# A change to a kernel

A Trainium2 kernel in raw Bass. Each change is traced through the code before it is run; then its result is given, and at the end why.

## The inputs

From the reference program:

~~~python
kernel_name = 'mk_hybrid_d1_jaxref_r4_9f74d3'
~~~

The reference program's inputs, by name, type and shape:

~~~text
L0_attn_a_x: float32 [4, 1024, 256]
L0_attn_a_Wq: float32 [256, 256]
L0_attn_a_bq: float32 [256]
L0_attn_a_Wk: float32 [256, 256]
L0_attn_a_bk: float32 [256]
L0_attn_a_Wv: float32 [256, 256]
L0_attn_a_bv: float32 [256]
L0_attn_a_Wo: float32 [256, 256]
L0_attn_a_bo: float32 [256]
L0_attn_b_Wqkv: float32 [256, 768]
L0_attn_b_bqkv: float32 [768]
L0_attn_b_Wout: float32 [256, 256]
L0_attn_b_bout: float32 [256]
L0_ffn_router_w: float32 [16, 256]
L0_ffn_router_b: float32 [16]
L0_ffn_w1: float32 [16, 256, 1024]
L0_ffn_b1: float32 [16, 1024]
L0_ffn_w2: float32 [16, 1024, 256]
L0_ffn_b2: float32 [16, 256]
~~~

## The kernel

This version passes the check below. Parts that the changes do not touch are left out, as marked.

~~~python
from contextlib import ExitStack
import concourse.bass as bass
import numpy as np
from concourse import mybir
F32 = mybir.dt.float32
BF16 = mybir.dt.bfloat16
F32R = mybir.dt.float32r
I32 = mybir.dt.int32
ALU = mybir.AluOpType
ACT = mybir.ActivationFunctionType
AX_X = mybir.AxisListType.X
AX_XY = mybir.AxisListType.XY
P = 128
# ... lines 14 to 19 left out
C_KEEP = 536
C_STRICT = 568
# ... lines 22 to 28 stand in the diff
    col = np.arange(P)[None, :]
    c[:, C_IDENT:C_IDENT + P] = p == col
    c[:, C_CAUSAL:C_CAUSAL + P] = p <= col
    c[:, C_HEAD8:C_HEAD8 + 8] = p // 16 == np.arange(8)[None, :]
    c[:, C_BLOCK:C_BLOCK + 272] = p // 16 == (np.arange(272) // 17 % 8)[None, :]
    c[:, C_KEEP:C_KEEP + tiles] = (np.arange(tiles) + 1) % batch_tiles != 0
    c[:, C_STRICT:C_STRICT + P] = p < col
# ... lines 36 to 41 stand in the diff
    if isinstance(count, int) and count <= 0:
        return
    eng.wait_ge(sem, count)
def pipeline(eng, tiles, depth, turn_tiles, step, loop=True):
    def peeled(its):
        for it in its:
# ... lines 48 to 56 left out
class Buffers:
    def __init__(self, nc, stack):
        self.nc, self.stack = nc, stack
    def sb(self, name, shape, dt=F32):
        return self.stack.enter_context(self.nc.sbuf_tensor(name, shape, dt))
    def ps(self, name, shape=(P, 512), dt=F32):
        return self.stack.enter_context(self.nc.psum_tensor(name, list(shape), dt))
    def sem(self, name):
        return self.stack.enter_context(self.nc.semaphore(name))
class Shared:
    def __init__(self, buffers):
        self.buffers, self.made = buffers, {}
    def sem(self, name):
        if name not in self.made:
            self.made[name] = self.buffers.sem(name)
        return self.made[name]
def linear_attention(nc, core, x_in, wqkT, wvT, woT, bqk, bv, bo, rwT, rb):
    x, xn_all, cst, NT = core.x, core.xn, core.cst, core.NT
# ... lines 75 to 77 left out
    GT, NG = core.GT, NT // core.GT
    DONE = (GT - 1 + LE) % GT
    with ExitStack() as stack:
        B = Buffers(nc, stack)
# ... lines 82 to 91 left out
        stats = B.sb("a_stats", [P, 2, 6])
# ... lines 93 to 114 left out
        xr = B.sb("a_xr", [P, 2, 256])
        xrT = B.sb("a_xrT", [P, KD, P])
        b_t, b_qk, b_v, b_s0, b_s1, b_o, b_st, b_c = [core.bank[i] for i in range(8)]
        b_s = [b_s0, b_s1]
# ... lines 119 to 125 stand in the diff
        xln_ready = B.sem("a_xln_ready")
        xlnT_psum = B.sem("a_xlnT_psum")
        xlnT_ready = B.sem("a_xlnT_ready")
        qk_psum = B.sem("a_qk_psum")
        v_psum = B.sem("a_v_psum")
        er_ready = B.sem("a_er_ready")
        phi_ready = B.sem("a_phi_ready")
        v_ready = B.sem("a_v_ready")
# ... lines 134 to 148 left out
        oT_ready = B.sem("a_oT_ready")
        y_psum = B.sem("a_y_psum")
# ... lines 151 to 157 stand in the diff
        logits_read = B.sem("a_logits_read")
        ident = cst[:, C_IDENT:C_IDENT + P]
        N_LOADS = 9
        with nc.Block() as block:
            @block.sync
            def _(sp):
                def tokens(b):
                    sp.dma_start(x[:, 8 * b:8 * b + 8, :],
                                 x_in[1024 * b:1024 * b + 1024, :].rearrange("(t p) d -> p t d", p=P)).then_inc(x_here, 16)
                tokens(0)
                sp.dma_start(cst[:, :], core.cst_dram).then_inc(loaded, 16)
                for dst, src in ((wqk, wqkT), (wv, wvT), (wo, woT), (rw, rwT)):
                    sp.dma_start(dst[:, :, :], src.rearrange("(k p) n -> p k n", p=P)).then_inc(loaded, 16)
                sp.dma_start(bias_qk[:, :], bqk.rearrange("(g p) -> p g", p=P), allow_slow_non_contiguous=True).then_inc(loaded, 16)
                for dst, src, width in ((bias_v, bv, 256), (bias_o, bo, 256), (bias_r, rb, 16)):
                    sp.dma_start(dst[:, :], src[None, :].to_broadcast([P, width])).then_inc(loaded, 16)
                sp.wait_ge(x_here, 16)
                for b in range(1, 4):
                    tokens(b)
                load_w1(sp, core, *core.first_layer, 0, 0)
# ... lines 178 to 185 stand in the diff
                pool.memset(core.minus_half[:, :], -0.5).then_inc(made, 1)
                pool.memset(state[:, :, :], 0.0).then_inc(made, 1)
                pool.memset(vaug[:, :, :, :], 1.0).then_inc(made, 1)
                pool.wait_ge(made, 3)
                pool.wait_ge(loaded, 16 * N_LOADS)
                FROM = GT + DONE + 3
                def step(it, u, turn, live):
                    par = u % 2
                    if live(LX):
                        i = it
                        at_least(pool, ln_chain, 3 * i + 3)
                        pool.tensor_tensor(rstd[:, par:par + 1], mv[:, par, 1:2], core.minus_half[:, :], ALU.pow).then_inc(ln_rstd, 1)
# ... lines 198 to 204 stand in the diff
                        i = it - LA
                        q = (par + LA) % 2
# ... lines 207 to 214 left out
                    if live(LC):
                        i = it - LC
                        q = (par + LC) % 2
                        at_least(pool, x_chain, 5 * i + 5)
                        pool.tensor_tensor(rstd2[:, q:q + 1], mv2[:, q, 1:2], core.minus_half[:, :], ALU.pow).then_inc(r_rstd, 1)
                    if live(LC):
# ... lines 221 to 227 stand in the diff
                    routing.scatter(pool, i)
                for g in (NG - 2, NG - 1):
                    routing.wait_scattered(pool, g)
            @block.scalar
            def _(act):
                act.wait_ge(loaded, 16 * N_LOADS)
                def step(it, u, turn, live):
                    par = u % 2
                    if live(LA):
# ... lines 237 to 239 left out
                        act.activation(xlnT[:, q, :, :], b_t[:, 0:256].rearrange("p (k t) -> p k t", k=KD), ACT.Copy).then_inc(xlnT_ready, 1)
# ... lines 241 to 272 left out
            def _(pe):
# ... lines 274 to 388 left out
            def _(dve):
# ... lines 390 to 424 left out
                def step(it, u, turn, live):
# ... lines 426 to 511 left out
                    if live(LC):
# ... lines 513 to 516 left out
                        dve.tensor_scalar(xr[:, q, :], x[:, i, :], mv2[:, q, 0:1], rstd2[:, q:q + 1],
                                          ALU.subtract, ALU.mult).then_inc(xr_ready, 1)
# ... lines 519 to 522 left out
class Routing:
    CHOOSE = range(1, 13)
    TAKE_COUNTS = range(13, 15)
    PLACE = range(15, 33)
# ... lines 527 to 533 stand in the diff
        self.rest = B.sb(name + "r_rest", [P, GT, NE])
        self.hot = B.sb(name + "r_hot", [P, 2, GT, NE])
        self.hot_pad = B.sb(name + "r_hot_pad", [P, (2 * GT + 1) * NE], BF16)
        self.strict = B.sb(name + "r_strict", [P, P], BF16)
        self.ones = B.sb(name + "r_ones", [P, P], BF16)
        self.base = B.sb(name + "r_base", [P, NE])
        self.top = B.sb(name + "r_top", [P, 2, GT])
        self.which = B.sb(name + "r_which", [P, 2, GT])
        self.pos = B.sb(name + "r_pos", [P, 2, GT])
        self.kept = B.sb(name + "r_kept", [P, 2, GT])
        self.where = B.sb(name + "r_where", [P, 2, GT])
        self.gate = B.sb(name + "r_gate", [P, 2, GT])
        self.gap = B.sb(name + "r_gap", [P, 2, GT])
        self.total = B.sb(name + "r_total", [P, GT])
        self.scatter_at = B.sb(name + "r_scatter_at", [P, 2, NT], I32)
        sem = core.shared.sem
        self.chain = sem("r_chain")
# ... lines 551 to 557 stand in the diff
        dve.memset(self.ones[:, :], 1.0)
        dve.memset(self.hot_pad[:, :], 0.0)
        dve.memset(self.base[:, :], 0.0)
    def vector(self, dve, g, n, at=None):
        core = self.core
        NE, GT, NT, CAP = core.NE, core.GT, core.NT, core.CAP
# ... lines 564 to 569 stand in the diff
        pos, kept, gate, gap, total, where = self.pos, self.kept, self.gate, self.gap, self.total, self.where
        if n > 1:
            dve.wait_ge(self.chain, self.STEPS * (g + self.first) + n - 1)
# ... lines 573 to 603 left out
        elif n == 21:
            ins = dve.tensor_tensor(where[:, :, :], pos[:, :, :], trash, ALU.subtract)
        elif n == 22:
            ins = dve.tensor_tensor(where[:, :, :], where[:, :, :], kept[:, :, :], ALU.mult)
# ... lines 608 to 615 stand in the diff
        elif n == 26:
            ins = dve.reciprocal(gate[:, 0, :], total[:, :])
# ... lines 618 to 621 left out
        elif n == 29:
            ins = dve.tensor_tensor(total[:, :], gate[:, 0, :], gate[:, 1, :], ALU.add)
        elif n == 30:
            ins = dve.tensor_scalar(total[:, :], total[:, :], 1e-9, None, ALU.add)
# ... lines 626 to 632 stand in the diff
            dve.tensor_tensor(gap[:, 0, :], top[:, 1, :], top[:, 0, :], ALU.subtract).then_inc(self.chosen, 1)
    def exponentials(self, act, g):
        act.wait_ge(self.chosen, g + self.first + 1)
        act.activation(self.gap[:, 1, :], self.gap[:, 0, :], ACT.Exp).then_inc(self.exp_ready, 1)
    def count(self, pe, g, at):
        NE, GT = self.core.NE, self.core.GT
        width = NE * (GT + 1)
        pe.wait_ge(self.chosen, g + self.first + 1)
# ... lines 641 to 645 left out
    def wait_counts_taken(self, pe, g):
# ... lines 647 to 656 stand in the diff
def load_w1(sp, core, w1, b1, e, u):
    loaded = core.shared.sem("e_w1_loaded")
    sp.dma_start(core.w1b[:, :, :], w1[bass.ds(e, 1), :, :].rearrange("o (k p) f -> p (o k) f", p=P)).then_inc(loaded, 16)
    sp.dma_start(core.b1b[:, u, :], b1[bass.ds(e, 1), :, :].rearrange("o p c -> (o p) c")).then_inc(loaded, 16)
def load_w2(sp, core, w2, e):
    loaded = core.shared.sem("e_w2_loaded")
    sp.dma_start(core.w2b[:, :, :], w2[bass.ds(e, 1), :, :].rearrange("o (c p) d -> p (o c) d", p=P)).then_inc(loaded, 16)
def experts(nc, core, w1, b1, w2, b2, name, call):
    NE, CAP = core.NE, core.CAP
    D, F = w1.shape[1], w1.shape[2]
    KD, KF, TS = D // P, F // P, CAP // P
    HALF = CAP // 2
    LT, LM = 0, 1
    BEFORE = NE * call
    with ExitStack() as stack:
        B = Buffers(nc, stack)
        w1b, w2b, b1b = core.w1b, core.w2b, core.b1b
        w1_high = B.sb(name + "e_w1_high", [P, KD, F], F32R)
        w1_low = B.sb(name + "e_w1_low", [P, KD, F], F32R)
# ... lines 676 to 682 stand in the diff
        h = B.sb(name + "e_h", [P, RING, CAP])
# ... lines 684 to 690 stand in the diff
        tok_loaded = [core.shared.sem(f"e_tok_loaded{u}") for u in range(2)]
        w1_halved = core.shared.sem("e_w1_halved")
        w1_split = core.shared.sem("e_w1_split")
        w2_halved = core.shared.sem("e_w2_halved")
        w2_split = core.shared.sem("e_w2_split")
        tokT_psum = core.shared.sem("e_tokT_psum")
        tokT_chain = core.shared.sem("e_tokT_chain")
        tokT_ready = core.shared.sem("e_tokT_ready")
        h_psum = core.shared.sem("e_h_psum")
        h_made = core.shared.sem("e_h_made")
        h_high = core.shared.sem("e_h_high")
# ... lines 702 to 708 stand in the diff
        def turns(eng, depth, step):
            first = 4
            for it in range(first):
                step(it, it % 2, it // 2, lambda lag, it=it: 0 <= it - lag < NE)
            with eng.Fori(first // 2, NE // 2) as turn:
                for u in range(2):
                    step(2 * turn + u, u, turn, lambda lag: True)
            for it in range(NE, NE + depth):
                step(it, it % 2, it // 2, lambda lag, it=it: 0 <= it - lag < NE)
        with nc.Block() as block:
            @block.sync
            def _(sp):
                def step(it, u, turn, live):
# ... lines 722 to 728 stand in the diff
                        at_least(sp, y_ready, TS * (g - 1))
                        sp.dma_start(b2b[:, u, :], b2[bass.ds(e, 1), :].to_broadcast([P, D])).then_inc(b2_loaded[u], 16)
# ... lines 731 to 752 stand in the diff
                    b, runs = T_GROUPS[n]
                    if n == 0:
                        pe.wait_ge(tok_loaded[u], 16 * ((turn + BEFORE // 2) + 1))
# ... lines 756 to 806 left out
            def _(act):
                def step(it, u, turn, live):
                    if live(LM):
                        e, g, v = it - LM, it - LM + BEFORE, 1 - u
                        act.wait_ge(w2_loaded, 16 * (g + 1))
                        at_least(act, y_psum, TS * g)
                        act.activation(w2_high[:, :, :], w2b[:, :, :], ACT.Copy).then_inc(w2_halved, 1)
                        for c in range(KF + 1):
                            if c < KF:
                                act.wait_ge(h_psum, KF * g + c + 1)
                                at_least(act, h_split, KF * g + c - RING + 1)
                                act.activation(h[:, c % RING, :].rearrange("p (a b) -> p a b", a=2), psum[:, 2 * (c % 2):2 * (c % 2) + 2, 0:HALF],
                                               ACT.Gelu, bias=b1b[:, v, c:c + 1]).then_inc(h_made, 1)
                            if c >= 1:
                                act.wait_ge(h_made, KF * g + c)
                                act.activation(hT_high[:, c - 1, :], h[:, (c - 1) % RING, :], ACT.Copy).then_inc(h_high, 1)
                    if live(0):
                        e, g = it, it + BEFORE
                        act.wait_ge(w1_loaded, 32 * (g + 1))
                        at_least(act, h_psum, KF * g)
                        act.activation(w1_high[:, :, :], w1b[:, :, :], ACT.Copy).then_inc(w1_halved, 1)
                turns(act, 1, step)
            @block.vector
            def _(dve):
                def transposed(g, u, n):
                    b, runs = T_GROUPS[n]
                    dve.wait_ge(tokT_psum, 3 * g + n + 1)
                    k0, t0, m = runs[0]
                    if len(runs) == 1:
                        at, src = (slice(None), u, k0, slice(P * t0, P * (t0 + m))), bank[b][:, 0:P * m]
                    else:
                        at = (slice(None), u, slice(None), slice(P * t0, P * (t0 + m)))
                        src = bank[b][:, 0:KD * P * m].rearrange("p (k s) -> p k s", k=KD)
# ... lines 840 to 845 stand in the diff
                            transposed(it + BEFORE, u, n)
                    else:
                        e, g = it - LM, it - LM + BEFORE
                        for c in range(KF):
                            dve.wait_ge(h_high, KF * g + c + 1)
                            dve.tensor_tensor(hT_low[:, c, :], h[:, c % RING, :], hT_high[:, c, :].bitcast(F32), ALU.subtract).then_inc(h_split, 1)
                            if live(LT) and c in T_AFTER:
                                transposed(it + BEFORE, u, T_AFTER.index(c))
# ... lines 854 to 910 stand in the diff
    NB = NT // BT
# ... lines 912 to 914 left out
    with ExitStack() as stack:
        B = Buffers(nc, stack)
# ... lines 917 to 925 left out
        stats = B.sb("n_stats", [P, 6])
# ... lines 927 to 964 left out
        xr = B.sb("n_xr", [P, 2, 256])
# ... lines 966 to 979 stand in the diff
        X_PER, Y_PER = 1 + 3 * ITERS - 1, 1 + ITERS
# ... lines 981 to 984 left out
        def first(b):
# ... lines 986 to 992 stand in the diff
        def batches(eng, project, pairs, inverse, rows, loop=True):
            def tail(b, step):
                if not first(b + 1):
# ... lines 996 to 1037 left out
            for step in range(3):
                tail(NB - 1, step)
# ... lines 1040 to 1045 stand in the diff
                sp.dma_start(bias_v[:, :], bv[None, :].to_broadcast([P, 256])).then_inc(S["loaded"], 16)
                sp.dma_start(bias_o[:, :], bo[None, :].to_broadcast([P, 256])).then_inc(S["loaded"], 16)
# ... lines 1048 to 1056 stand in the diff
                pool.wait_ge(S["made"], 3)
                pool.memset(z_blk[TOP, :, 16:17], 1.0).then_inc(S["made"], 1)
                pool.memset(z_blk[LOW, :, 33:34], 1.0).then_inc(S["made"], 1)
                def project(b, t, stage):
# ... lines 1061 to 1068 stand in the diff
                        at_least(pool, S["s1_psum"], 2 * BT * b)
                        for k in range(KD):
# ... lines 1071 to 1074 left out
                def inverse(b, n, what, group):
# ... lines 1076 to 1078 left out
                def rows(b, step):
                    if 0 <= step - 2 < BT:
                        i = BT * b + step - 2
                        pool.wait_ge(S["x_chain"], 5 * i + 5)
                        pool.tensor_tensor(rstd2[:, :], mv2[:, 1:2], core.minus_half[:, :], ALU.pow).then_inc(S["r_rstd"], 1)
# ... lines 1084 to 1095 stand in the diff
                for g in (NB - 2, NB - 1):
                    routing.wait_scattered(pool, g)
            @block.scalar
            def _(act):
                act.wait_ge(S["loaded"], 16 * 8)
                act.wait_ge(S["made"], 5)
                def project(b, t, stage):
                    i = BT * b + t
                    if stage == "transpose":
                        act.wait_ge(S["xlnT_psum"], i + 1)
                        at_least(act, S["v_psum"], i - 1)
                        act.activation(xlnT[:, t % 2, :, :], bank[4][:, 0:256].rearrange("p (k t) -> p k t", k=KD), ACT.Copy).then_inc(S["xlnT_ready"], 1)
# ... lines 1108 to 1116 left out
                def pairs(b, step):
# ... lines 1118 to 1141 left out
                def inverse(b, n, what, group):
# ... lines 1143 to 1157 left out
                def rows(b, step):
# ... lines 1159 to 1183 left out
            def _(pe):
                pe.wait_ge(S["loaded"], 16 * 8)
                pe.wait_ge(S["made"], 5)
                def project(b, t, stage):
# ... lines 1188 to 1207 left out
                def pairs(b, step):
# ... lines 1209 to 1259 left out
                def inverse(b, n, what, group):
# ... lines 1261 to 1288 left out
                def rows(b, step):
# ... lines 1290 to 1346 left out
            def _(dve):
                dve.wait_ge(S["loaded"], 16 * 8)
                dve.wait_ge(S["made"], 5)
                routing.prepare(dve)
                def variance(src, st, m, chain, done):
                    dve.memset(tick[:, 0:1], 0.0)
                    dve.bn_stats(st, src).then_inc(chain, 1)
                    at_least(dve, chain, done + 1)
                    dve.memset(tick[:, 1:2], 0.0)
                    dve.bn_aggr(m, st).then_inc(chain, 1)
                    at_least(dve, chain, done + 2)
                    dve.tensor_scalar(m[:, 1:2], m[:, 1:2], LN_EPS, None, ALU.add).then_inc(chain, 1)
# ... lines 1359 to 1368 stand in the diff
                        dve.tensor_scalar(xln[:, u, :], x[:, i, :], mv[:, 0:1], rstd[:, :], ALU.subtract, ALU.mult).then_inc(S["xln_ready"], 1)
                    if stage == "v":
                        dve.wait_ge(S["v_psum"], i + 1)
                        if t == 0:
                            at_least(dve, S["b3_psum"], PR * b)
                        dve.tensor_tensor(v[:, t, :], bank[6][:, 0:256], bias_v[:, :], ALU.add).then_inc(S["v_ready"], 1)
                    if stage == "sums":
                        dve.wait_ge(S["qk_ready"], i + 1)
# ... lines 1377 to 1384 left out
                def pairs(b, step):
# ... lines 1386 to 1442 left out
                def inverse(b, n, what, group):
# ... lines 1444 to 1458 left out
                def rows(b, step):
# ... lines 1460 to 1477 left out
                        dve.tensor_tensor(x[:, i, :], x[:, i, :], bank[5][:, 256:512], ALU.add).then_inc(S["x_chain"], 1)
                        dve.wait_ge(S["x_chain"], 5 * i + 1)
                        dve.tensor_tensor(x[:, i, :], x[:, i, :], bias_o[:, :], ALU.add).then_inc(S["x_chain"], 1)
                        dve.wait_ge(S["x_chain"], 5 * i + 2)
                        variance(x[:, i, :], stats2[:, :], mv2[:, :], S["x_chain"], 5 * i + 2)
                    if 0 <= step - 1 < BT:
# ... lines 1484 to 1489 left out
                        dve.tensor_tensor(o[:, u, :].rearrange("p (h e) -> p h e", h=16), ops[:, :, 0:16],
                                          den[:, :].unsqueeze(2).to_broadcast([P, 16, 16]), ALU.mult).then_inc(S["o_ready"], 1)
                    if 0 <= step - 2 < BT:
# ... lines 1493 to 1496 left out
                        dve.tensor_scalar(xr[:, u, :], x[:, i, :], mv2[:, 0:1], rstd2[:, :], ALU.subtract, ALU.mult).then_inc(S["xr_ready"], 1)
                    if 0 <= step - 3 < BT:
# ... lines 1499 to 1505 stand in the diff
class Core:
    pass
def build_program(nc, a, out):
    with ExitStack() as stack:
        B = Buffers(nc, stack)
        core = Core()
        core.NT, core.NE, core.CAP, core.GT = 32, 16, 640, 8
        slots, spare = core.NE * core.CAP, 2 * core.NT * P
        core.x = B.sb("x_tokens", [P, core.NT, 256])
# ... lines 1515 to 1526 stand in the diff
        core.w1b = B.sb("expert_w1", [P, D // P, F])
        core.w2b = B.sb("expert_w2", [P, F // P, D])
# ... lines 1529 to 1544 stand in the diff
    z = {k.removeprefix("L0_"): np.asarray(v) for k, v in inputs.items()}
    wqkv, bqkv = z["attn_b_Wqkv"], z["attn_b_bqkv"]
# ... lines 1547 to 1567 left out
    }
# ... lines 1569 to 1575 stand in the diff
~~~

## The check

Each version is built for the chip and then run in the instruction-level simulator with its race detector on. The run must end, and the outputs must be finite and agree with the reference within bounds. A version can fail by a data race, a semaphore race, a deadlock, NaN or inf, wrong values, a read of memory that it has not written, or a refusal by the build. The simulator fills memory that was never written with NaN and refuses most reads of bytes that still belong to an earlier tile.

## Change 1, to the kernel above

~~~diff
--- before.py
+++ after.py
@@ -22,7 +22,11 @@
 C_IOTA = 696
 C_EYE7 = 712
 C_TRASH = 904
-C_WIDTH = 968
+C_TOKEN = 968
+C_EMPTY = 1000
+C_WIDTH = 1005
+ROW = 260
+SPARE = 640
 def constants(batch_tiles, tiles):
     c = np.zeros((P, C_WIDTH), np.float32)
     p = np.arange(P)[:, None]
@@ -36,6 +40,8 @@
     c[:, C_IOTA:C_IOTA + 16] = np.arange(16)
     for n, f in enumerate((7.0, 15.0, 13.0)):
         c[:, C_EYE7 + 64 * n:C_EYE7 + 64 * n + 64] = f * (p % 64 == np.arange(64)[None, :])
+    c[:, C_TOKEN:C_TOKEN + tiles] = np.arange(tiles)[None, :] * P + p + 1
+    c[:, C_EMPTY:C_EMPTY + 5] = tiles * P + 1 + p * 5 + np.arange(5)[None, :]
     c[:, C_TRASH:C_TRASH + 2 * tiles] = np.arange(2 * tiles)[None, :] * P + p
     return c
 def at_least(eng, sem, count):
@@ -119,7 +125,7 @@
         loaded = B.sem("a_loaded")
         x_here = B.sem("a_x_here")
         zero_made = B.sem("a_zero_made")
-        zero = B.sb("a_zero", [P, 2560])
+        zero = B.sb("a_zero", [P, 10 * ROW])
         made = B.sem("a_made")
         ln_chain = B.sem("a_ln_chain")
         ln_rstd = B.sem("a_ln_rstd")
@@ -151,7 +157,7 @@
         x_chain = B.sem("a_x_chain")
         r_rstd = B.sem("a_r_rstd")
         xr_ready = B.sem("a_xr_ready")
-        xr_kept = B.sem("a_xr_kept")
+        xr_kept = core.xn_kept[0]
         xrT_psum = B.sem("a_xrT_psum")
         xrT_ready = B.sem("a_xrT_ready")
         logits_psum = B.sem("a_logits_psum")
@@ -178,8 +184,15 @@
                 load_w2(sp, core, core.second_layer, 0)
                 sp.wait_ge(zero_made, 1)
                 slots = core.NE * core.CAP
-                sp.dma_start(core.slots_dram[0:slots, :].rearrange("(p a b) d -> p a (b d)", p=P, b=10),
-                             zero[:, :].unsqueeze(1).to_broadcast([P, slots // P // 10, 2560])).then_inc(core.zeroed, 16)
+                for slots_dram in core.slots_dram:
+                    sp.dma_start(slots_dram[0:slots, :].rearrange("(p a b) d -> p a (b d)", p=P, b=10),
+                                 zero[:, :].unsqueeze(1).to_broadcast([P, slots // P // 10, 10 * ROW])).then_inc(core.zeroed, 16)
+                for target in core.target:
+                    sp.dma_start(target[P * NT:P * NT + SPARE, :].rearrange("(p t) d -> p t d", t=SPARE // P),
+                                 zero[:, 0:SPARE // P * 256].rearrange("p (t d) -> p t d", d=256)).then_inc(core.zeroed, 16)
+                for t in range(0, NT, 4):
+                    sp.wait_ge(x_chain, 5 * (t + 3) + 2)
+                    sp.dma_start(core.target[0][P * t:P * t + 4 * P, :].rearrange("(t p) d -> p t d", p=P), x[:, t:t + 4, :]).then_inc(core.target_filled, 16)
             @block.gpsimd
             def _(pool):
                 pool.memset(zero[:, :], 0.0).then_inc(zero_made, 1)
@@ -198,7 +211,7 @@
                     k = it - FROM
                     if k >= 0:
                         if k == 0:
-                            pool.wait_ge(core.zeroed, 16)
+                            pool.wait_ge(core.zeroed, 16 * 4)
                         pool.wait_ge(xr_kept, k + 1)
                         routing.scatter(pool, k)
                     if live(LA):
@@ -221,7 +234,7 @@
                         i = it - LC
                         q = (par + LC) % 2
                         at_least(pool, xr_ready, i + 1)
-                        pool.tensor_copy(xn_all[:, i, :], xr[:, q, :]).then_inc(xr_kept, 1)
+                        pool.tensor_copy(xn_all[:, i, 0:256], xr[:, q, :]).then_inc(xr_kept, 1)
                 pipeline(pool, NT, LE, GT, step, loop=False)
                 for i in range(NT + LE - FROM, NT):
                     pool.wait_ge(xr_kept, i + 1)
@@ -527,7 +540,7 @@
     STEPS = 32
     def __init__(self, core, buffers, name, call):
         B, NT, NE, GT = buffers, core.NT, core.NE, core.GT
-        self.core, self.first = core, NT // GT * call
+        self.core, self.first, self.call = core, NT // GT * call, call
         self.logits = B.sb(name + "r_logits", [P, GT, NE])
         self.key = B.sb(name + "r_key", [P, GT, NE])
         self.eq = B.sb(name + "r_eq", [P, GT, NE])
@@ -551,7 +564,6 @@
         self.chosen = sem("r_chosen")
         self.exp_ready = sem("r_exp_ready")
         self.counts_psum = sem("r_counts_psum")
-        self.slots_ready = sem("r_slots_ready")
         self.scattered = [sem(f"r_scattered{odd}") for odd in range(2)]
     def prepare(self, dve):
         dve.tensor_copy(self.strict[:, :], self.core.cst[:, C_STRICT:C_STRICT + P])
@@ -564,6 +576,7 @@
         SLOTS = NE * CAP
         wide = [P, GT, NE]
         tiles = bass.ds(g * GT, GT)
+        ring = tiles if self.call == 0 else slice(g % 2 * GT, g % 2 * GT + GT)
         iota = core.cst[:, C_IOTA:C_IOTA + NE].unsqueeze(1).to_broadcast(wide)
         trash = core.cst[:, C_TRASH:C_TRASH + 2 * NT].rearrange("p (r t) -> p r t", r=2)[:, :, tiles]
         key, eq, rest, hot, which, top = self.key, self.eq, self.rest, self.hot, self.which, self.top
@@ -608,8 +621,7 @@
         elif n == 23:
             ins = dve.tensor_tensor(where[:, :, :], where[:, :, :], trash, ALU.add)
         elif n == 24:
-            dve.tensor_scalar(self.scatter_at[:, :, tiles], where[:, :, :], float(SLOTS), None, ALU.add).then_inc(self.slots_ready, 1)
-            ins = dve.scalar_tensor_tensor(core.gather_at[:, :, tiles], pos[:, :, :], float(SLOTS), kept[:, :, :], ALU.add, ALU.mult)
+            ins = dve.tensor_scalar(self.scatter_at[:, :, tiles], where[:, :, :], float(SLOTS), None, ALU.add)
         elif n == 25:
             dve.wait_ge(self.exp_ready, g + self.first + 1)
             ins = dve.tensor_scalar(total[:, :], gap[:, 1, :], 1.0, None, ALU.add)
@@ -626,7 +638,11 @@
         elif n == 31:
             ins = dve.reciprocal(total[:, :], total[:, :])
         else:
-            ins = dve.tensor_tensor(core.weight[:, :, tiles], gate[:, :, :], total[:, :].unsqueeze(1).to_broadcast([P, 2, GT]), ALU.mult)
+            dve.wait_ge(self.core.xn_kept[self.call], GT * (g + 1))
+            dve.tensor_copy(core.xn[:, ring, 258:259], which[:, 0, :].unsqueeze(2))
+            dve.tensor_copy(core.xn[:, ring, 259:260], core.cst[:, C_TOKEN:C_TOKEN + NT][:, tiles].unsqueeze(2))
+            ins = dve.tensor_tensor(core.xn[:, ring, 256:258].rearrange("p t r -> p r t"), gate[:, :, :],
+                                    total[:, :].unsqueeze(1).to_broadcast([P, 2, GT]), ALU.mult)
         ins.then_inc(self.chain, 1)
         if n == 12:
             dve.wait_ge(self.chain, self.STEPS * (g + self.first) + n)
@@ -647,10 +663,10 @@
         pe.wait_ge(self.chain, self.STEPS * (g + self.first) + 14)
     def scatter(self, pool, i):
         core = self.core
-        pool.wait_ge(self.slots_ready, i // core.GT + self.first + 1)
+        pool.wait_ge(self.chain, self.STEPS * (i // core.GT + self.first + 1))
         for r in range(2):
             pool.indirect_dma_start(
-                out=core.slots_dram[:, :], out_offset=bass.IndirectOffsetOnAxis(ap=self.scatter_at[:, r, i:i + 1], axis=0),
+                out=core.slots_dram[self.call][:, :], out_offset=bass.IndirectOffsetOnAxis(ap=self.scatter_at[:, r, i:i + 1], axis=0),
                 in_=core.xn[:, i % core.xn.shape[1], :], in_offset=None).then_inc(self.scattered[i // core.GT % 2], 16)
     def wait_scattered(self, pool, g):
         pool.wait_ge(self.scattered[g % 2], 16 * 2 * self.core.GT * (self.first // 2 + g // 2 + 1))
@@ -676,7 +692,12 @@
         w2_high = B.sb(name + "e_w2_high", [P, KF, D], F32R)
         w2_low = B.sb(name + "e_w2_low", [P, KF, D], F32R)
         b2b = B.sb(name + "e_b2", [P, 2, D])
-        tok = B.sb(name + "e_tok", [P, 2, TS, D])
+        tok = B.sb(name + "e_tok", [P, 2, TS, ROW])
+        gap = B.sb(name + "e_gap", [P, TS])
+        empty = B.sb(name + "e_empty", [P, TS])
+        weight = B.sb(name + "e_weight", [P, 2, TS])
+        row_at = B.sb(name + "e_row_at", [P, 2, TS], I32)
+        b2w = B.sb(name + "e_b2w", [P, TS, D])
         tokT_high = B.sb(name + "e_tokT_high", [P, 2, KD, CAP], F32R)
         tokT_low = B.sb(name + "e_tokT_low", [P, 2, KD, CAP], F32R)
         RING = 4
@@ -684,7 +705,7 @@
         hT_high = B.sb(name + "e_hT_high", [P, KF, CAP], F32R)
         hT_low = B.sb(name + "e_hT_low", [P, KF, CAP], F32R)
         y = B.sb(name + "e_y", [P, 2, TS, D])
-        psum, bank = core.psum, core.bank
+        psum, bank, cst = core.psum, core.bank, core.cst
         w1_loaded = core.shared.sem("e_w1_loaded")
         w2_loaded = core.shared.sem("e_w2_loaded")
         b2_loaded = [core.shared.sem(f"e_b2_loaded{u}") for u in range(2)]
@@ -702,7 +723,11 @@
         h_split = core.shared.sem("e_h_split")
         y_psum = core.shared.sem("e_y_psum")
         y_ready = core.shared.sem("e_y_ready")
-        y_stored = [core.shared.sem(f"e_y_stored{u}") for u in range(2)]
+        y_added = [core.shared.sem(f"e_y_added{u}") for u in range(2)]
+        meta_chain = core.shared.sem("e_meta_chain")
+        meta_ready = core.shared.sem("e_meta_ready")
+        b2w_ready = core.shared.sem("e_b2w_ready")
+        target = core.target[call]
         ident = core.cst[:, C_IDENT:C_IDENT + P]
         T_AFTER = [1, 3, 5]
         T_GROUPS = [(6, [(0, 0, 4)]), (7, [(1, 0, 4)]), (6, [(0, 4, TS - 4), (1, 4, TS - 4)])]
@@ -722,7 +747,8 @@
                     if live(0):
                         e, g = it, it + BEFORE
                         at_least(sp, tokT_psum, 3 * (g - 1))
-                        sp.dma_start(tok[:, u, :, :], core.slots_dram[bass.ds(e * CAP, CAP), :].rearrange("(p t) d -> p t d", t=TS)).then_inc(tok_loaded[u], 16)
+                        at_least(sp, meta_ready, g - 1)
+                        sp.dma_start(tok[:, u, :, :], core.slots_dram[call][bass.ds(e * CAP, CAP), :].rearrange("(p t) d -> p t d", t=TS)).then_inc(tok_loaded[u], 16)
                         if not (isinstance(it, int) and it == 0):
                             at_least(sp, w1_split, g)
                             load_w1(sp, core, w1, b1, e, u)
@@ -731,22 +757,40 @@
                         if not (isinstance(it, int) and it == 0):
                             at_least(sp, w2_split, g)
                             load_w2(sp, core, w2, e)
-                    if live(2):
-                        e, g = it - 2, it - 2 + BEFORE
-                        at_least(sp, y_ready, TS * (g + 1))
-                        sp.dma_start(core.expert_out[bass.ds(e * CAP, CAP), :].rearrange("(p t) d -> p t d", t=TS), y[:, u, :, :]).then_inc(y_stored[u], 16)
-                turns(sp, 2, step)
-                for u in range(2):
-                    sp.wait_ge(y_stored[u], 16 * (NE // 2) * (call + 1))
+                turns(sp, 0, step)
             @block.gpsimd
             def _(pool):
                 def step(it, u, turn, live):
-                    e, g = it, it + BEFORE
-                    pool.wait_ge(w1_halved, g + 1)
-                    pool.tensor_tensor(w1_low[:, :, :], w1b[:, :, :], w1_high[:, :, :].bitcast(F32), ALU.subtract).then_inc(w1_split, 1)
-                    pool.wait_ge(w2_halved, g + 1)
-                    pool.tensor_tensor(w2_low[:, :, :], w2b[:, :, :], w2_high[:, :, :].bitcast(F32), ALU.subtract).then_inc(w2_split, 1)
-                turns(pool, 0, step)
+                    if live(0):
+                        e, g = it, it + BEFORE
+                        pool.wait_ge(w1_halved, g + 1)
+                        pool.tensor_tensor(w1_low[:, :, :], w1b[:, :, :], w1_high[:, :, :].bitcast(F32), ALU.subtract).then_inc(w1_split, 1)
+                        pool.wait_ge(w2_halved, g + 1)
+                        pool.tensor_tensor(w2_low[:, :, :], w2b[:, :, :], w2_high[:, :, :].bitcast(F32), ALU.subtract).then_inc(w2_split, 1)
+                    if live(LM):
+                        e, g, v = it - LM, it - LM + BEFORE, 1 - u
+                        before = turn - 1 if u == 0 else turn
+                        others = before if v == 1 else before - 1
+                        if isinstance(it, int) and it == LM:
+                            pool.wait_ge(core.target_filled, 16 * 8 * (call + 1))
+                        else:
+                            pool.wait_ge(y_added[1 - v], 16 * TS * (others + 1 + BEFORE // 2))
+                        for t in range(TS):
+                            pool.wait_ge(y_ready, TS * g + t + 1)
+                            pool.indirect_dma_start(
+                                out=target[:, :], out_offset=bass.IndirectOffsetOnAxis(ap=row_at[:, v, t:t + 1], axis=0),
+                                in_=y[:, v, t, :], in_offset=None, compute_op=ALU.add).then_inc(y_added[v], 16)
+                    if live(0):
+                        e, g = it, it + BEFORE
+                        pool.wait_ge(meta_ready, g + 1)
+                        pool.wait_ge(b2_loaded[u], 16 * (turn + 1 + BEFORE // 2))
+                        at_least(pool, y_ready, TS * g)
+                        for t in range(TS):
+                            ins = pool.tensor_scalar(b2w[:, t, :], b2b[:, u, :], weight[:, u, t:t + 1], None, ALU.mult)
+                        ins.then_inc(b2w_ready, 1)
+                turns(pool, 1, step)
+                for u in range(2):
+                    pool.wait_ge(y_added[u], 16 * TS * (NE // 2) * (call + 1))
             @block.tensor
             def _(pe):
                 def transposes(g, u, turn, n):
@@ -840,6 +884,18 @@
                     dve.tensor_copy(tokT_high[at], src).then_inc(tokT_chain, 1)
                     dve.wait_ge(tokT_chain, 3 * g + n + 1)
                     dve.tensor_tensor(tokT_low[at], src, tokT_high[at].bitcast(F32), ALU.subtract).then_inc(tokT_ready, 1)
+                def placing(e, g, u):
+                    if isinstance(e, int) and e == 0:
+                        dve.wait_ge(tok_loaded[0], 16 * (BEFORE // 2 + 1))
+                    at_least(dve, y_ready, TS * (g - 1))
+                    w0, w1, first, token = [tok[:, u, :, n:n + 1].rearrange("p t o -> p (t o)") for n in range(256, 260)]
+                    dve.tensor_tensor(gap[:, :], w0, w1, ALU.subtract)
+                    dve.scalar_tensor_tensor(empty[:, :], token, 0.0, cst[:, C_EMPTY:C_EMPTY + TS], ALU.is_equal, ALU.mult).then_inc(meta_chain, 1)
+                    dve.wait_ge(meta_chain, 2 * g + 1)
+                    dve.scalar_tensor_tensor(gap[:, :], first, cst[:, bass.ds(e + C_IOTA, 1)], gap[:, :], ALU.is_equal, ALU.mult)
+                    dve.scalar_tensor_tensor(row_at[:, u, :], token, -1.0, empty[:, :], ALU.add, ALU.add).then_inc(meta_chain, 1)
+                    dve.wait_ge(meta_chain, 2 * g + 2)
+                    dve.tensor_tensor(weight[:, u, :], gap[:, :], w1, ALU.add).then_inc(meta_ready, 1)
                 def step(it, u, turn, live):
                     if not live(LM):
                         for n in range(3):
@@ -854,57 +910,15 @@
                     if live(LM):
                         e, g, v = it - LM, it - LM + BEFORE, 1 - u
                         before = turn - 1 if u == 0 else turn
-                        at_least(dve, y_stored[v], 16 * (before + BEFORE // 2))
-                        dve.wait_ge(b2_loaded[v], 16 * (before + 1 + BEFORE // 2))
+                        at_least(dve, y_added[v], 16 * TS * (before + BEFORE // 2))
+                        dve.wait_ge(b2w_ready, g + 1)
                         for t in range(TS):
                             dve.wait_ge(y_psum, TS * g + t + 1)
-                            dve.tensor_tensor(y[:, v, t, :], bank[4 + t % 2][:, 0:D], b2b[:, v, :], ALU.add).then_inc(y_ready, 1)
+                            dve.scalar_tensor_tensor(y[:, v, t, :], bank[4 + t % 2][:, 0:D], weight[:, v, t:t + 1], b2w[:, t, :],
+                                                     ALU.mult, ALU.add).then_inc(y_ready, 1)
+                    if live(0):
+                        placing(it, it + BEFORE, u)
                 turns(dve, 1, step)
-class Gathered:
-    RING = 4
-    def __init__(self, core, buffers, name, call):
-        self.core, self.turns, self.tiles = core, core.NT // self.RING * call, core.NT * call
-        self.rows = buffers.sb(name + "g_rows", [P, self.RING, 2, 256])
-        self.fetched = [core.shared.sem(f"g_fetched{u}") for u in range(self.RING)]
-        self.added = core.shared.sem("g_added")
-    def gather(self, pool, i):
-        core, R = self.core, self.RING
-        if i >= R:
-            pool.wait_ge(self.added, 2 * (i - R + 1 + self.tiles))
-        for r in range(2):
-            pool.indirect_dma_start(
-                out=self.rows[:, i % R, r, :], out_offset=None, in_=core.expert_out[:, :],
-                in_offset=bass.IndirectOffsetOnAxis(ap=core.gather_at[:, r, i:i + 1], axis=0)).then_inc(self.fetched[i % R], 16)
-    def add(self, dve, turn, u, i):
-        x = self.core.x
-        dve.wait_ge(self.fetched[u], 32 * (turn + 1 + self.turns))
-        for r in range(2):
-            dve.scalar_tensor_tensor(x[:, i, :], self.rows[:, u, r, :], self.core.weight[:, r, bass.ds(i, 1)], x[:, i, :],
-                                     ALU.mult, ALU.add).then_inc(self.added, 1)
-            dve.wait_ge(self.added, 2 * (i + self.tiles) + r + 1)
-def combine(nc, core, out):
-    NT, x, R = core.NT, core.x, Gathered.RING
-    with ExitStack() as stack:
-        B = Buffers(nc, stack)
-        rows_in = Gathered(core, B, "c_", 1)
-        stored = B.sem("c_stored")
-        with nc.Block() as block:
-            @block.gpsimd
-            def _(pool):
-                for i in range(NT):
-                    rows_in.gather(pool, i)
-            @block.vector
-            def _(dve):
-                with dve.Fori(0, NT // R) as turn:
-                    for u in range(R):
-                        rows_in.add(dve, turn, u, R * turn + u)
-            @block.sync
-            def _(sp):
-                with sp.Fori(0, NT // R) as turn:
-                    sp.wait_ge(rows_in.added, 2 * (R * (turn + 1) + rows_in.tiles))
-                    sp.dma_start(out[bass.ds(turn * R * P, R * P), :].rearrange("(t p) d -> p t d", p=P),
-                                 x[:, bass.ds(turn * R, R), :]).then_inc(stored, 16)
-                sp.wait_ge(stored, 16 * (NT // R))
 def nystrom_attention(nc, core, wqkT, wvT, woT, bqk, bv, bo, rwT, rb):
     x, xn_all, cst, NT = core.x, core.xn, core.cst, core.NT
     KD, BT = 2, 8
@@ -966,14 +980,14 @@
         xrT = B.sb("n_xrT", [P, KD, P])
         psum, bank = core.psum, core.bank
         routing = Routing(core, B, "n_", 1)
-        rows_in = Gathered(core, B, "n_", 0)
-        names = ("loaded made ln_chain rstd_ready xln_ready xlnT_psum xlnT_ready qk_psum v_psum qk_ready v_ready sums_ready "
+        names = ("loaded made x_here ln_chain rstd_ready xln_ready xlnT_psum xlnT_ready qk_psum v_psum qk_ready v_ready sums_ready "
                  "q_moved q_blk_ready k_blk_ready s2_psum s2_chain s2_shifted e2_ready k_ready kT_psum kT_ready kT_blk_ready "
                  "s3_psum s3_chain neg3_ready e3_ready e3T_psum e3Ta_ready e3Tb_ready b3_psum b3_chain w_ready "
                  "xa_psum xb_psum xa_read xb_read ya_psum yb_psum ya_read yb_read "
                  "s1_psum s1_chain s1_shifted e1_ready e1T_psum e1Ta_ready e1Tb_ready o_psum o_chain o_ready oT_psum oT_ready "
                  "y_psum x_chain r_rstd xr_ready xr_kept xrT_psum xrT_ready logits_psum logits_read").split()
-        S = {name: B.sem("n_" + name) for name in names}
+        S = {name: B.sem("n_" + name) for name in names if name != "xr_kept"}
+        S["xr_kept"] = core.xn_kept[1]
         ident = cst[:, C_IDENT:C_IDENT + P]
         eye = [cst[:, C_EYE7 + 64 * n:C_EYE7 + 64 * n + 64].unsqueeze(1).to_broadcast([P, 4, 64]) for n in range(3)]
         TOP, LOW = slice(0, 64), slice(64, P)
@@ -986,7 +1000,7 @@
             return isinstance(b, int) and b == 0
         SLOTS = 2 * (BT - 1) + 7
         def stages(slot, project, b):
-            for lag, stage in ((2, "normalise"), (3, "transpose"), (5, "v"), (4, "qk"), (0, "add"), (1, "stats"), (6, "sums")):
+            for lag, stage in ((2, "normalise"), (3, "transpose"), (5, "v"), (4, "qk"), (1, "stats"), (6, "sums")):
                 t, odd = divmod(slot - lag, 2)
                 if not odd and 0 <= t < BT:
                     project(b, t, stage)
@@ -1040,6 +1054,8 @@
         with nc.Block() as block:
             @block.sync
             def _(sp):
+                for t in range(0, NT, BT):
+                    sp.dma_start(x[:, t:t + BT, :], core.target[0][P * t:P * t + BT * P, :].rearrange("(t p) d -> p t d", p=P)).then_inc(S["x_here"], 16)
                 for dst, src in ((wqk, wqkT), (wv, wvT), (wo, woT), (rw, rwT)):
                     sp.dma_start(dst[:, :, :], src.rearrange("(k p) n -> p k n", p=P)).then_inc(S["loaded"], 16)
                 sp.dma_start(bias_qk[:, :], bqk.rearrange("(g p) -> p g", p=P), allow_slow_non_contiguous=True).then_inc(S["loaded"], 16)
@@ -1048,9 +1064,11 @@
                 sp.dma_start(bias_r[:, :], rb[None, :].to_broadcast([P, 16])).then_inc(S["loaded"], 16)
                 load_w1(sp, core, *core.first_layer, 0, 0)
                 load_w2(sp, core, core.second_layer, 0)
+                for t in range(0, NT, 4):
+                    sp.wait_ge(S["x_chain"], 5 * (t + 3) + 2)
+                    sp.dma_start(core.target[1][P * t:P * t + 4 * P, :].rearrange("(t p) d -> p t d", p=P), x[:, t:t + 4, :]).then_inc(core.target_filled, 16)
             @block.gpsimd
             def _(pool):
-                AHEAD = 2
                 pool.memset(p_blk[:, :, :], 0.0).then_inc(S["made"], 1)
                 pool.memset(q3_blk[:, :, :], 0.0).then_inc(S["made"], 1)
                 pool.memset(z_blk[:, :, :], 0.0).then_inc(S["made"], 1)
@@ -1061,8 +1079,6 @@
                     if stage == "stats":
                         pool.wait_ge(S["ln_chain"], 3 * (BT * b + t) + 3)
                         pool.tensor_tensor(rstd[:, :], mv[:, 1:2], core.minus_half[:, :], ALU.pow).then_inc(S["rstd_ready"], 1)
-                        if BT * b + t + AHEAD < NT:
-                            rows_in.gather(pool, BT * b + t + AHEAD)
                 def pairs(b, step):
                     if step == 2:
                         pool.wait_ge(S["sums_ready"], 2 * BT * b + 2 * BT)
@@ -1084,12 +1100,10 @@
                         pool.wait_ge(S["xr_ready"], i + 1)
                         if step == 2 and b >= 2:
                             routing.wait_scattered(pool, b - 2)
-                        pool.tensor_copy(xn_all[:, i % (2 * BT), :], xr[:, step % 2, :]).then_inc(S["xr_kept"], 1)
+                        pool.tensor_copy(xn_all[:, i % (2 * BT), 0:256], xr[:, step % 2, :]).then_inc(S["xr_kept"], 1)
                 def send(i):
                     pool.wait_ge(S["xr_kept"], i + 1)
                     routing.scatter(pool, i)
-                for i in range(AHEAD):
-                    rows_in.gather(pool, i)
                 batches(pool, project, pairs, inverse, rows, loop=False)
                 for i in range(NT - BT, NT):
                     send(i)
@@ -1359,10 +1373,10 @@
                 def project(b, t, stage):
                     i, u = BT * b + t, t % 2
                     if stage == "stats":
+                        if i == 0:
+                            dve.wait_ge(S["x_here"], 16 * (NT // BT))
                         at_least(dve, S["xln_ready"], i)
                         variance(x[:, i, :], stats[:, :], mv[:, :], S["ln_chain"], 3 * i)
-                    if stage == "add":
-                        rows_in.add(dve, BT // rows_in.RING * b + t // rows_in.RING, t % rows_in.RING, i)
                     if stage == "normalise":
                         dve.wait_ge(S["rstd_ready"], i + 1)
                         at_least(dve, S["xlnT_psum"], i - 1)
@@ -1499,7 +1513,7 @@
                         i = BT * b + step - 3
                         dve.wait_ge(S["logits_psum"], i + 1)
                         dve.tensor_tensor(routing.logits[:, step - 3, :], bank[6][:, 256:272], bias_r[:, :], ALU.add).then_inc(S["logits_read"], 1)
-                batches(dve, project, pairs, inverse, rows)
+                batches(dve, project, pairs, inverse, rows, loop=False)
                 dve.wait_ge(S["logits_read"], NT)
                 for k in range(1, routing.STEPS + 1):
                     routing.vector(dve, NB - 1, k, bank[7])
@@ -1515,12 +1529,12 @@
         core.cst = B.sb("const", [P, C_WIDTH])
         core.cst_dram = a["const"]
         core.minus_half = B.sb("minus_half", [P, 1])
-        core.gather_at = B.sb("gather_at", [P, 2, core.NT], I32)
-        core.weight = B.sb("gate_weight", [P, 2, core.NT])
         core.psum = B.ps("psum", [P, 8, 512])
         core.bank = [core.psum[:, i, :] for i in range(8)]
-        core.slots_dram = nc.dram_tensor("slots_dram", [slots + spare, 256], F32, kind="Internal").ap()
-        core.expert_out = nc.dram_tensor("expert_out", [slots, 256], F32, kind="Internal").ap()
+        core.slots_dram = [nc.dram_tensor(f"slots_dram{n}", [slots + spare, ROW], F32, kind="Internal").ap() for n in range(2)]
+        core.target = [nc.dram_tensor("x_middle", [P * core.NT + SPARE, 256], F32, kind="Internal").ap(), out]
+        core.target_filled = B.sem("target_filled")
+        core.xn_kept = [B.sem(f"xn_kept{n}") for n in range(2)]
         core.zeroed = B.sem("zeroed")
         core.first_layer, core.second_layer = (a["w1"], a["b1"]), a["w2"]
         _, D, F = a["w1"].shape
@@ -1529,16 +1543,15 @@
         core.b1b = B.sb("expert_b1", [P, 2, F // P])
         core.shared = Shared(B)
         with ExitStack() as tokens:
-            core.xn = Buffers(nc, tokens).sb("xn_tokens_a", [P, core.NT, 256])
+            core.xn = Buffers(nc, tokens).sb("xn_tokens_a", [P, core.NT, ROW])
             linear_attention(nc, core, a["x"], a["a_wqkT"], a["a_wvT"], a["a_woT"], a["a_bqk"], a["a_bv"], a["a_bo"],
                              a["rwT"], a["rb"])
         experts(nc, core, a["w1"], a["b1"], a["w2"], a["b2"], "f_", 0)
         with ExitStack() as tokens:
-            core.xn = Buffers(nc, tokens).sb("xn_tokens_b", [P, 2 * core.GT, 256])
+            core.xn = Buffers(nc, tokens).sb("xn_tokens_b", [P, 2 * core.GT, ROW])
             nystrom_attention(nc, core, a["n_wqk"], a["n_wv"], a["n_wo"], a["n_bqk"], a["n_bv"], a["n_bo"],
                               a["rwT"], a["rb"])
         experts(nc, core, a["w1"], a["b1"], a["w2"], a["b2"], "g_", 1)
-        combine(nc, core, out)
 def kernel(**inputs):
     import concourse.bacc as _bacc
     from concourse.bass_utils import run_bass_kernel_spmd as _run
@@ -1569,7 +1582,7 @@
     arrays = {k: np.ascontiguousarray(v) for k, v in arrays.items()}
     nc = _bacc.Bacc("TRN2", target_bir_lowering=False, num_devices=1)
     aps = {k: nc.dram_tensor("in_" + k, v.shape, mybir.dt.from_np(v.dtype), kind="ExternalInput").ap() for k, v in arrays.items()}
-    out = nc.dram_tensor("out", [4096, 256], F32, kind="ExternalOutput").ap()
+    out = nc.dram_tensor("out", [4096 + SPARE, 256], F32, kind="ExternalOutput").ap()
     build_program(nc, aps, out)
     r = _run(nc, [{"in_" + k: v for k, v in arrays.items()}], core_ids=[0])
-    return np.asarray(r.results[0]["out"]).reshape(4, 1024, 256)
+    return np.asarray(r.results[0]["out"])[:4096].reshape(4, 1024, 256)
~~~

### Trace

1. The diff, hunk by hunk.
- Constants: `C_TOKEN`, `C_EMPTY`, `C_WIDTH = 1005`, `ROW = 260`, `SPARE = 640`.
- Linear block: `zero` grows to 2600 columns; `xr_kept` becomes `core.xn_kept[0]`; four zeroing DMAs; eight DMAs copy `x` to `target[0]`; the pool waits for `16 * 4`; the copy into `xn_all` is 256 wide.
- Routing: `slots_ready` goes; `scatter` waits for the whole chain; step 24 loses `gather_at`; step 32 writes columns 256 to 259 of `core.xn`; `slots_dram` is one tensor per call.
- Experts: new `gap`, `empty`, `weight`, `row_at`, `b2w`; `placing`; accumulating scatters on the pool counted by `y_added`; `y_stored`, `Gathered` and `combine` go.
- Nystrom: `x` is reloaded from `target[0]`, `x_here` is new, `x` goes to `target[1]`, and the DVE uses `loop=False`.
- Build: `out` has 4736 rows and the host takes the first 4096.

2. Constants. 904 + 64 = 968, 968 + 32 = 1000, 1000 + 5 = 1005. Token values are 1 to 4096. An empty slot gives -1 + 4097 + 5p + n, so 4096 to 4735, distinct over p and n, inside 4096 + 640 rows.

3. Zeroing. Slots are 16*640 = 10240 = 128*8*10 rows, and 10*260 = 2600 columns match. Two slot tensors and two spare areas give four increments of 16, met by `pool.wait_ge(core.zeroed, 16 * 4)` before the first scatter. The spare copy is 5 rows a partition, from `zero[:, 0:1280]`.

4. Copy to `target`. Does it read a finished `x`? The Nystrom lines show count 5i+1 after the add, 5i+2 after the bias, then three statistics increments. The linear pool's `5 * i + 5` has the same period; its adds are left out. Eight DMAs give 128 per call, and `pool.wait_ge(core.target_filled, 16 * 8 * (call + 1))` waits for 128 and 256, full totals. That line closes the order before any accumulate.

5. Step 32. The DVE waits for `GT * (g + 1)` copies, then writes the four columns; the pool waits for `STEPS * (group + first + 1)`, on the last of the three. The two preceding copies have no increment; they are earlier on the same FIFO engine, as `prepare`'s writes of `strict` and `ones` are before `chosen`. Columns 256:260 are all written before the 260-wide scatter. In call 1, batch 2 reuses ring half 0: the pool runs `routing.wait_scattered(pool, b - 2)` before its copies, and the DVE waits for those copies, so scatters of batch 0 are over.

6. Can the later wait deadlock? The linear pool scatters k = 8g at iteration 8g + GT + DONE + 3 for g = 0 to 2, and k = 24 in the loop after the pipeline, and stalls there until step 32. The DVE lines placing the PLACE range are left out, as are the Nystrom `send` positions. Step 32's own wait needs tile 8g+7 copied at iteration 8g+7+LC, before the scatter of that group. The printed lines show no cycle; the schedule itself stays unseen.

7. `ring` needs an integer `g` in call 1, since it builds a plain slice; `loop=False` on the DVE supplies it, and `if i == 0` too. In call 0 it is the `bass.ds` form.

8. Expert turn counts. Pool at it=1: u=1, v=0, waits for the fill. it=2: u=0, turn=1, v=1, before=0, others=0, waits for `y_added[0]` >= 80: expert 0 complete. it=3: v=0, before=1, others=0, waits for `y_added[1]` >= 80: expert 1. it=9: v=0, turn=4, others=3, 320: experts 1, 3, 5, 7. it=16: turn=8, v=1, before=7, 640: eight even experts. Call 1 adds 8 turns through `BEFORE // 2`. A repeated token in different experts is therefore added serially, as an accumulating DMA demands. Inside one expert the five scatters have distinct rows, since a token's two choices differ and empty rows are distinct.

9. Does `y` get overwritten early? DVE it=3 writes `y[0]` for expert 2 after `y_added[0]` >= 80*1: expert 0's five scatters. All sixteen parts of all five must arrive, and the next scatters on that semaphore follow `y_ready`, so no later increment fills the count.

10. `placing`. `gap` is written, then `empty` with an increment; the wait 2g+1 covers both in FIFO order. `gap` is rewritten, `row_at` increments, wait 2g+2, then `weight`. Weight is w0 if `first == e`, else w1; an empty slot gives 0. The tokens arrive by the explicit wait for e=0, and otherwise after the PE's `tok_loaded` wait through `tokT_psum`. Reload of `tok[u]` waits for `meta_ready >= g-1`, i.e. placing of g-2. `tensor_scalar` on the pool uses SBUF only; the DVE's y operation has one PSUM tensor. The views `p t o -> p (t o)` merge a size-1 inner dimension, a five-element strided view.

11. `row_at[u]` rewrite. Placing(2) writes `row_at[:, 0]`, used by expert 0's scatters. Which line orders them? `at_least(dve, y_ready, TS * (g - 1))` covers only the DVE's own work. `y_added[1]` at it=2 asks for 0. But `dve.wait_ge(b2w_ready, g + 1)` with g=1 waits for the pool's step 1, whose `b2w` instructions follow the expert 0 scatter instructions on that queue. The Trainium skill's DMA page states that a GpSimd core computes the descriptors of such a DMA; with indices consumed there, the rewrite comes after. Completion of the transfers is not awaited. If the offsets counted as read until completion, this pair would be unordered. This remains the least secure access.

12. `b2w` is one buffer. The pool writes expert g after `y_ready >= TS*g`, the end of g-1's reads. `b2b[u]` reload waits for y of g-2, which followed `b2w` of g-2. `weight[u]` is rewritten after `b2w_ready` for g-1. These close.

13. Cycle test in experts. The pool at step it waits for `w2_halved` of it, which waits for y matmuls of it-1; those need the DVE draining, which needs `b2w_ready` of it-1 from pool step it-1, and `y_added` of it-3, issued in pool step it-2. Pool `b2w` of it needs placing(it), at the end of DVE step it, whose waits on the pool are all for earlier pool work. No loop. The last scatters are awaited at 16*5*8*(call+1) = 640 and 1280.

14. Nystrom reload. `target[0]` is read after the experts' block ends with those waits; the DVE waits for 64 = four DMAs before the first statistics. Removed gather waits guarded only removed buffers.

15. Space. Expert growth is `b2w` 5120 bytes, `tok` 160 and small tiles, against the removed 512; other widths grow by 512, 160, 148 and, in Nystrom, 256 bytes, and Nystrom loses the 8 KiB of `g_rows`. The full total cannot be formed.

16. Forecast. No certain fault was found. The riskiest access is the rewrite of `row_at`, closed through the `b2w_ready` wait if offsets are consumed at issue; next is the unseen routing schedule. A pass is the likelier result, with a data race as the main alternative.

Verdict before the run: it passes the check (chance of passing: 69 in 100).

### Result

The version failed with a data race.

~~~text
RaceCondition: Single-core race (core 0)
WRITE(f_e_row_at) without proper synchronization with prior op READ(f_e_row_at) that updates e_y_added0 to 16, but this WRITE only waited on e_y_added0 >= 0.
Prior Instruction I-4509 :  PL DMACopy out=[dt.float32@x_middle_set:[[256, 4736], [1, 256]]] in=[dt.float32@f_e_y_set:[[2560, 128], [1, 256]], dt.int32@f_e_row_at_set:[[10, 128], [1, 1]], R[Pool_last_index_4507]] queue=qPoolDynamic mode=Copy oob_is_err=True cce_op=AluOpType.add single_packet=False ant_dge_precooked=False  update:S[e_y_added0]+=16
Current Instruction I-6821 : DVE TensorScalarPtr out=[dt.int32@f_e_row_at_set:[[10, 128], [1, 5]]] in=[dt.float32@f_e_tok_set+259:[[2600, 128], [260, 5]], -1, dt.float32@f_e_empty_set:[[5, 128], [1, 5]]] op0=AluOpType.add reverse0=False op1=AluOpType.add reverse1=False apply_transpose=False is_tensor_scalar_addr=False is_scalar_tensor_tensor=True is_tensor_tensor_scan=False negate_second_output=False  update:S[e_meta_chain]++1
Prior Instruction Traceback:
  File 
~~~

## Why change 1 failed

Another version passed the same check. Against the failing version (the hunks that bear on the fault; 3 others are left out):

~~~diff
--- before.py
+++ after.py
@@ -884,10 +885,11 @@
                     dve.tensor_copy(tokT_high[at], src).then_inc(tokT_chain, 1)
                     dve.wait_ge(tokT_chain, 3 * g + n + 1)
                     dve.tensor_tensor(tokT_low[at], src, tokT_high[at].bitcast(F32), ALU.subtract).then_inc(tokT_ready, 1)
-                def placing(e, g, u):
+                def placing(e, g, u, turn):
                     if isinstance(e, int) and e == 0:
                         dve.wait_ge(tok_loaded[0], 16 * (BEFORE // 2 + 1))
                     at_least(dve, y_ready, TS * (g - 1))
+                    at_least(dve, y_added[u], 16 * TS * (turn + BEFORE // 2))
                     w0, w1, first, token = [tok[:, u, :, n:n + 1].rearrange("p t o -> p (t o)") for n in range(256, 260)]
                     dve.tensor_tensor(gap[:, :], w0, w1, ALU.subtract)
                     dve.scalar_tensor_tensor(empty[:, :], token, 0.0, cst[:, C_EMPTY:C_EMPTY + TS], ALU.is_equal, ALU.mult).then_inc(meta_chain, 1)
@@ -917,7 +919,7 @@
                             dve.scalar_tensor_tensor(y[:, v, t, :], bank[4 + t % 2][:, 0:D], weight[:, v, t:t + 1], b2w[:, t, :],
                                                      ALU.mult, ALU.add).then_inc(y_ready, 1)
                     if live(0):
-                        placing(it, it + BEFORE, u)
+                        placing(it, it + BEFORE, u, turn)
                 turns(dve, 1, step)
 def nystrom_attention(nc, core, wqkT, wvT, woT, bqk, bv, bo, rwT, rb):
     x, xn_all, cst, NT = core.x, core.xn, core.cst, core.NT
~~~

In call 0 each expert scatter has `ap=row_at[:, v, t:t + 1]` as its offset operand and signals completion through `.then_inc(y_added[v], 16)`. I-4509 is the scatter that brings `e_y_added0` to 16: expert 0, t = 0. I-6821 is the `row_at[:, u, :]` write in `placing`, first reusing half 0 at it = 2.

Before that write the DVE's `at_least` on `y_added[v]` names half v = 1 with count 0, which issues no wait; the DVE waits for `b2w_ready` >= 2 and for its own `y_ready`. None waits for `y_added[0]`, hence "only waited on e_y_added0 >= 0". `b2w_ready` shows only that later Pool compute finished. The pool's own wait for `y_added[0]` >= 80 stands in its step 2, after the increment that releases the DVE.

The deciding rule comes from the message: the offset read lasts until the DMA's completion increment.

The repair adds `at_least(dve, y_added[u], 16 * TS * (turn + BEFORE // 2))`, fed by the new `turn` argument. At it = 2 it asks for 16*5*1 = 80, all five scatters of expert 0. This is a real ordering cure.

Harm on a chip is unclear (not run): the Trainium skill's DMA page says Q7 cores generate the descriptors, but not when the offsets of an indirect DMA are last read.

The trace in hindsight. Step 11 found the exact pair and closed it wrongly: "with indices consumed there, the rewrite comes after". The page cited gives who builds descriptors, not the end of the offset read; the same page names the completion semaphore as the ordering an author has. The step itself wrote "Completion of the transfers is not awaited", which was the failure. Putting the two DVE rewrites side by side would have shown it: at it = 2 the `y` rewrite is guarded by the count of its own half v = 1 (still 0 there), while `placing` rewrites half u = 0 of `row_at` with no `y_added[u]` wait.

Step 12 closes `weight[u]` soundly, since its readers are compute instructions with awaited results; `row_at` differs by having a DMA reader.

Step 10 took `which[:, 0, :]` as the plain expert number, although its encoding is not printed; that claim was unproved.

The counts of steps 8, 9 and 14 recount correctly.

To carry over. When an on-chip offset table for an indirect DMA is double-buffered, check that whoever rewrites a half waits for that same half's DMA completion count. A signal from later compute on the issuing queue did not satisfy the race detector here.
